# A change to a kernel

A Trainium2 kernel in raw Bass. Each change is traced through the code before it is run; then its result is given, and at the end why.

## The inputs

From the reference program:

~~~python
kernel_name = 'mk_seq_postln_d1_jaxref_r8_92af12'
~~~

The reference program's inputs, by name, type and shape:

~~~text
L0_attn_x: float32 [8, 1024, 128]
L0_attn_gamma: float32 [128]
L0_attn_beta: float32 [128]
L0_attn_f_in_w: float32 [512, 128]
L0_attn_f_conv_w: float32 [256, 1, 4]
L0_attn_f_conv_b: float32 [256]
L0_attn_f_xproj_w: float32 [40, 256]
L0_attn_f_dt_w: float32 [256, 8]
L0_attn_f_dt_b: float32 [256]
L0_attn_f_A_log: float32 [256, 16]
L0_attn_f_D: float32 [256]
L0_attn_f_out_w: float32 [128, 256]
L0_attn_b_in_w: float32 [512, 128]
L0_attn_b_conv_w: float32 [256, 1, 4]
L0_attn_b_conv_b: float32 [256]
L0_attn_b_xproj_w: float32 [40, 256]
L0_attn_b_dt_w: float32 [256, 8]
L0_attn_b_dt_b: float32 [256]
L0_attn_b_A_log: float32 [256, 16]
L0_attn_b_D: float32 [256]
L0_attn_b_out_w: float32 [128, 256]
L0_ffn_Wg: float32 [128, 8]
L0_ffn_bg: float32 [8]
L0_ffn_W0: float32 [8, 128, 512]
L0_ffn_b0: float32 [8, 512]
L0_ffn_W1: float32 [8, 128, 512]
L0_ffn_b1: float32 [8, 512]
L0_ffn_W2: float32 [8, 512, 128]
L0_ffn_b2: float32 [8, 128]
~~~

## The kernel

This version passes the check below. Parts that the changes do not touch are left out, as marked.

~~~python
from contextlib import ExitStack
import concourse.bass as bass
import numpy as np
from concourse import mybir
F32 = mybir.dt.float32
BF16 = mybir.dt.bfloat16
ALU = mybir.AluOpType
ACT = mybir.ActivationFunctionType
AX_X = mybir.AxisListType.X
EXP_LN_TABLES = "natural_log_exp_and_others"
B, L, D = 8, 1024, 128
P = 128
DI = 2 * D
NH = DI // P
N = 16
TAPS = 4
R = 8
CH = 512
NC = L // CH
BLK = L // P
CB = CH // P
NSEG = 2 * NC
STEPS = NSEG * N
# ... lines 24 to 31 stand in the diff
XR = 3 * BC + R
DIRS = ("f_", "b_")
C_SLOTS = 4
PREPARE = {0: ("u", 0), 1: ("u", 1), 8: ("xdbl", 0), 9: ("rest", 0),
           10: ("dt", 0), 11: ("dt", 1), 12: ("low", 0), 13: ("dtu", 0)}
Z_SLOTS = {6: 1, 23: 2, 38: 3, 53: 0}
FINISH = {1: ("gate", 0), 2: ("turn", 0), 3: ("turn", 1), 4: ("out", 0), 5: ("residual", 0)}
# ... lines 39 to 56 stand in the diff
    if local in FINISH:
        name, i = FINISH[local]
        tiles.append((name, (seg - 1) // NSEG, (seg - 1) % NSEG, i))
    if local in PREPARE:
        name, i = PREPARE[local]
        tiles.append((name, (seg + 1) // NSEG, (seg + 1) % NSEG, i))
        if name == "xdbl":
# ... lines 64 to 81 stand in the diff
        events.append(("z", 0 if s else 1, s, 0))
    if r == 0 and 0 <= u < UNITS:
        events.append(("gates", -1, u))
    if k in Z_SLOTS:
        s = Z_SLOTS[k]
        later.append(("z", 0 if s else 1, s, 1))
# ... lines 88 to 114 stand in the diff
    with ExitStack() as ctx:
        def sb(name, shape, dt=F32):
            return ctx.enter_context(nc.sbuf_tensor(name, shape, dt))
        def psum(name, shape, dt=F32):
            return ctx.enter_context(nc.psum_tensor(name, shape, dt))
        def sem(name):
            return ctx.enter_context(nc.semaphore(name))
        ident = sb("ident", [P, P])
        flip = sb("flip", [P, P])
        pick = sb("pick", [3 * BC, BC], BF16)
        prio = sb("prio", [P, E])
# ... lines 126 to 134 left out
        d_skip = sb("d_skip", [P, 2, NH])
        out_w = sb("out_w", [P, 2, NH, D])
        gamma = sb("gamma", [P, 1])
# ... lines 138 to 149 stand in the diff
        mean = sb("mean", [P, BLK])
        apart = sb("apart", [P, BLK])
        rstd = sb("rstd", [P, BLK])
        var = sb("var", [P, BLK])
        newton = sb("newton", [P, BLK])
        xnT = sb("xnT", [P, 2, TAPS - 1 + L])
        uc = sb("uc", [P, NH, CH])
        gate = sb("gate", [P, 2, CB, DI])
        parts = sb("parts", [3 * BC, 2, CH], BF16)
        rest = sb("rest", [P, CH])
# ... lines 160 to 163 left out
        du = sb("du", [P, NH, CH])
        decay = sb("decay", [P, 4, NH, CH])
        c_rep = sb("c_rep", [P, C_SLOTS, CH])
        drive = sb("drive", [P, 2, NH, CH])
        state = sb("state", [P, 4, NH, CH])
# ... lines 169 to 181 stand in the diff
        gap = sb("gap", [P, BLK])
        ratio = sb("ratio", [P, BLK])
# ... lines 184 to 198 stand in the diff
        stats_ready, var_ready, log_ready, root_ready = sem("stats_ready"), sem("var_ready"), sem("log_ready"), sem("root_ready")
        scratch_ready, scratch_free, chain = sem("scratch_ready"), sem("scratch_free"), sem("chain")
        xn_ready, taps_ready, uc_ready = sem("xn_ready"), sem("taps_ready"), sem("uc_ready")
        hi_ready, rest_ready, mid_ready, parts_ready = sem("hi_ready"), sem("rest_ready"), sem("mid_ready"), sem("parts_ready")
        exp_ready, soft_ready, dt_ready = sem("exp_ready"), sem("soft_ready"), sem("dt_ready")
        dtu_ready, du_ready = sem("dtu_ready"), sem("du_ready")
        b_ready, rows_stored = sem("b_ready"), sem("rows_stored")
        c_loaded = [sem(f"c_loaded_{i}") for i in range(C_SLOTS)]
        decay_ready, drive_ready, scan_ready = sem("decay_ready"), sem("drive_ready"), sem("scan_ready")
        summed_rows = sem("summed_rows")
# ... lines 209 to 218 stand in the diff
        def tile_wait(eng, b, tile):
            wait(eng, scratch_ready, tile_count(b, tile))
        def left_wait(eng, b, tile):
            wait(eng, scratch_free, tile_count(b, tile))
        def last_count(b, k):
            s, n = divmod(k, N)
            d, c = divmod(s, NC)
            return b * 2 * (NC - 1) * N + (d * (NC - 1) + c) * N + n + 1
# ... lines 227 to 232 left out
        for i, d in enumerate(DIRS):
# ... lines 234 to 243 left out
            ]
            for c in range(3):
                mamba_loads.append((xproj[:, i, :, c * BC:(c + 1) * BC],
# ... lines 247 to 257 stand in the diff
            sp.sem_inc(stored, 16)
            sp.dma_start(xn[:], x_rows[0]).then_inc(x_loaded, 16)
            for dst, src in mamba_loads:
                sp.dma_start(dst, src).then_inc(mamba_loaded, 16)
# ... lines 262 to 268 stand in the diff
                        s = arg[0]
                        sp.wait_ge(hi_ready, q * NSEG + s + 1)
                        if q * NSEG + s >= 2:
# ... lines 272 to 281 left out
                    elif name == "res_load" and b > 0:
                        sp.wait_ge(x1_ready, b)
                        sp.dma_start(res[:], x_rows[b]).then_inc(res_loaded, 16)
                    elif name == "xn_load":
                        tile_wait(sp, b, ("xnT", 1, 0, 2 * NC - 1))
# ... lines 287 to 295 stand in the diff
            claimed = []
            def claim(b):
                wait(pe, scratch_free, before(b, lambda i: len(tiles_of(i))) + len(claimed))
                claimed.append(b)
# ... lines 300 to 322 left out
            def scratch_tile(b, q, name, s, i):
# ... lines 324 to 364 left out
                elif name == "out":
                    claim(b)
                    for j in range(CB):
                        for h in range(NH):
                            mm = pe.matmul(scratch[:, j * D:(j + 1) * D], y_turn[:, h, j * P:(j + 1) * P],
                                           out_w[:, d, h, :], start=(h == 0), stop=(h == NH - 1))
                elif name == "x1T":
                    if i == 0:
# ... lines 373 to 420 stand in the diff
                    elif name == "sum":
                        sum_states(b, b + off, *arg)
# ... lines 423 to 434 stand in the diff
            iterations(iteration)
        @block.scalar
        def _(act):
# ... lines 438 to 448 left out
            def root(b, event):
                nth = before(b, lambda i: len(norms_of(i))) + norms_of(b).index(event)
                act.wait_ge(var_ready, nth + 1)
                act.activation(rstd[:], var[:], ACT.Ln).then_inc(log_ready, 1)
# ... lines 453 to 472 stand in the diff
                                   bias=beta[:], scale=gamma[:]).then_inc(scratch_free, 1)
                elif name == "u":
                    wait(act, dtu_ready, q * NSEG + s)
                    act.activation(uc[:, i, :], scratch[:], ACT.Identity,
                                   bias=conv_b[:, d, i:i + 1]).then_inc(scratch_free, 1)
# ... lines 478 to 489 left out
                elif name == "dt":
# ... lines 491 to 494 left out
                    if i == NH - 1:
                        left_wait(act, b, event)
                        act.activation(dt[:, s % 2], dt[:, s % 2], ACT.Exp, scale=-1.0).then_inc(exp_ready, 1)
                        act.wait_ge(exp_ready, q * NSEG + s + 1)
                        act.activation(dt[:, s % 2], dt[:, s % 2], ACT.Ln, bias=1.0).then_inc(soft_ready, 1)
# ... lines 500 to 506 stand in the diff
                    act.activation(x1T[:, i * CH:(i + 1) * CH], scratch[:], ACT.Copy).then_inc(scratch_free, 1)
# ... lines 508 to 517 stand in the diff
                for event in events_of(b):
                    name, off, *arg = event
                    if name == "decay":
                        decays(b + off, *arg)
                    elif name == "spread":
                        root(b, event)
                    elif name == "mid":
                        s = arg[0]
                        act.wait_ge(rest_ready, (b + off) * NSEG + s + 1)
                        act.activation(parts[BC:2 * BC, s % 2, :], rest[BC:2 * BC, :], ACT.Copy)
                        act.activation(mid[2 * BC:, :], rest[2 * BC:3 * BC, :], ACT.Copy).then_inc(mid_ready, 1)
                    elif name == "comb":
                        act.wait_ge(gap_ready, b + off + 1)
# ... lines 531 to 538 stand in the diff
            act.wait_ge(a_ready, 1)
            act.activation(a_neg[:], a_exp[:], ACT.Copy, scale=-1.0).then_inc(a_ready, 1)
            act.wait_ge(a_ready, 2)
# ... lines 542 to 570 stand in the diff
                if which == 0:
                    dve.wait_ge(x_loaded, 16 * (q + 1))
# ... lines 573 to 601 stand in the diff
                ins.then_inc(done, 1)
            def drive_step(q, k):
# ... lines 604 to 622 left out
            def times_u(q, s):
# ... lines 624 to 627 left out
                wait(dve, summed, q * STEPS + N * (s - 1) + 1)
                for h in range(NH):
                    ins = dve.tensor_scalar(du[:, h, :], uc[:, h, :], d_skip[:, s // NC, h:h + 1], None, ALU.mult)
# ... lines 631 to 686 stand in the diff
                    if name == "drive":
                        drive_step(q, *arg)
# ... lines 689 to 718 left out
                    elif name == "residual":
# ... lines 720 to 725 left out
                        dve.scalar_tensor_tensor(res[:, at:at + CB, :], res[:, at:at + CB, :], 1.0 if d else 2.0,
                                                 rest[:].rearrange("p (i e) -> p i e", i=CB), ALU.mult,
                                                 ALU.add).then_inc(summed_rows, 1)
                    elif name == "best":
# ... lines 730 to 744 stand in the diff
                dve.tensor_tensor(in_u[:, i], taps(i).rearrange("p e t -> p t e"),
                                  in_w[:, i:i + 1, 0:DI].to_broadcast([P, TAPS, DI]), ALU.mult).then_inc(taps_ready, 1)
# ... lines 747 to 769 left out
    rows = _np.arange(3 * BC)[:, None] % BC == _np.arange(BC)[None, :]
# ... lines 771 to 782 left out
~~~

## The check

Each version is built for the chip and then run in the instruction-level simulator with its race detector on. The run must end, and the outputs must be finite and agree with the reference within bounds. A version can fail by a data race, a semaphore race, a deadlock, NaN or inf, wrong values, a read of memory that it has not written, or a refusal by the build. The simulator fills memory that was never written with NaN and refuses most reads of bytes that still belong to an earlier tile.

## Change 1, to the kernel above

~~~diff
--- before.py
+++ after.py
@@ -24,8 +24,13 @@
 E = 8
 HID = 512
 HB = HID // P
-UNITS = NC * E
-SUBS = UNITS * HB
+TILES = 2 * BLK + E - 1
+UNITS = (TILES + 1) // 2
+SLOTS = TILES * P
+RING = 6
+TILE_DMAS = 5
+ROWS3 = 3 * HB
+BIAS = 3 * P
 EPS = 1e-5
 NEG = -3.0e38
 BC = 2 * N
@@ -39,18 +44,22 @@
 NEXT_NORM = {17: ("stats", 0), 18: ("spread", 0), 20: ("normal", 0), 29: ("xnT", 0), 30: ("xnT", 1),
              45: ("xnT", 2), 46: ("xnT", 3)}
 ROUTE = {6: ("stats", 1), 7: ("spread", 1), 8: ("normal", 1), 9: ("x1T", 0), 10: ("logits", 0), 11: ("best", 0),
-         12: ("comb", 0), 13: ("combT", 0), 14: ("b2", 0)}
-SECOND = ("x1T", "combT", "b2")
-OUT_NORM = {61: ("stats", 2), 62: ("spread", 2), 63: ("normal", 2)}
-FFN_FROM = 11
-SP_EVENTS = {2: ("store", -2), 12: ("res_load", 0), 52: ("xn_load", 2)}
+         12: ("comb", 0), 13: ("rank", 0)}
+SECOND = ("x1T",)
+OUT_NORM = {5: ("combine", 0), 9: ("stats", 2), 10: ("spread", 2), 12: ("normal", 2)}
+SCATTER = {15: 0, 16: 4, 17: 8, 18: 12}
+GATHER = {0: 0, 1: 4, 2: 8, 3: 12}
+FFN_FROM = 23
+SP_EVENTS = {14: ("store", -2), 12: ("res_load", 0), 52: ("xn_load", 2)}
 def slot_events(k):
     def at(step):
         return step // STEPS, step % STEPS
     seg, local = divmod(k, N)
     u, r = divmod(k - FFN_FROM, 3)
     events = [("c_load", *at(k + 3)), ("decay", *at(k + 2))]
-    hidden = [("hidden", -1, u * HB + j) for j in ((), (0, 1), (2, 3))[r] if 0 <= u < UNITS]
+    if k in GATHER:
+        events += [("gather", -2, GATHER[k] + j) for j in range(4)]
+    hidden = [("hidden", -1, 2 * u + j) for j in ((), (0,), (1,))[r] if 0 <= 2 * u + j < TILES]
     events += hidden
     events += [("drive", *at(k + 1)), ("scan", 0, k), ("sum", *at(k - 2))]
     tiles = []
@@ -64,18 +73,24 @@
             tiles.append(("rows_store", (seg + 1) // NSEG, (seg + 1) % NSEG, 0))
         if name == "dt" and i == 0:
             tiles.append(("mid", (seg + 1) // NSEG, (seg + 1) % NSEG, 0))
-    for table, off in ((NEXT_NORM, 1), (ROUTE, -1), (OUT_NORM, -1)):
+    for table, off in ((NEXT_NORM, 1), (ROUTE, -1), (OUT_NORM, -2)):
         if k in table:
             tiles.append((table[k][0], off, 0, table[k][1]))
     events += tiles
     if k in SP_EVENTS:
         events.append(SP_EVENTS[k])
-    for du, j in ((), ((-1, 2), (-1, 3)), ((0, 0), (0, 1)))[r]:
-        if 0 <= u + du < UNITS:
-            events.append(("down", -1, (u + du) * HB + j))
-    events += [("product",) + e[1:] for e in hidden]
-    if r == 1 and 0 <= u - 1 < UNITS:
-        events.append(("add", -1, u - 1))
+    if k in SCATTER:
+        events += [("scatter", -1, SCATTER[k] + j) for j in range(4)]
+    ahead, rest = divmod(k - FFN_FROM + 4, 3)
+    if rest == 0:
+        events += [("tile_load", -1, i) for i in (2 * ahead, 2 * ahead + 1) if 0 <= i < TILES]
+    if r == 0 and 0 <= u - 1 < UNITS:
+        events.append(("down", -1, u - 1))
+    if r == 1 and u == UNITS:
+        events.append(("y_last", -1))
+    if r == 2 and 0 <= u + 1 < UNITS:
+        events.append(("xT", -1, u + 1))
+    events += [("hg",) + e[1:] for e in hidden]
     later = [(e[0], e[1], e[2], 1) for e in tiles if e[0] in SECOND]
     if k in Z_SLOTS:
         s = Z_SLOTS[k]
@@ -88,27 +103,20 @@
     events.append(("b_row", *at(k + 2)))
     return events + later
 ITERATION = [e for k in range(STEPS) for e in slot_events(k)]
-SCRATCH_TILES = ("u", "z", "xdbl", "dt", "turn", "out", "xnT", "x1T", "logits", "combT", "b2")
-LINKS = {"spread": 2, "normal": 4, "stats": 0, "best": 12, "comb": 5}
+SCRATCH_TILES = ("u", "z", "xdbl", "dt", "turn", "out", "xnT", "x1T", "logits", "rank")
 def events_of(b):
-    return [e for e in ITERATION if not isinstance(b, int) or 0 <= b + e[1] < B]
+    return [e for e in ITERATION if 0 <= b + e[1] < B]
 def before(b, count):
-    if isinstance(b, int):
-        return sum(count(i) for i in range(-1, b))
-    return before(1, count) + (b - 1) * count(1)
+    return sum(count(i) for i in range(-1, b))
 def tiles_of(b):
     return [e for e in events_of(b) if e[0] in SCRATCH_TILES]
 def norms_of(b):
     return [e for e in events_of(b) if e[0] == "spread"]
 def iterations(do):
-    for b in range(-1, B + 1):
+    for b in range(-1, B + 2):
         do(b)
-FFN = [("g", HB * e[2] + j) if e[0] == "gates" else ("h", e[2]) for e in ITERATION
-       if e[0] in ("gates", "hidden") for j in range(HB if e[0] == "gates" else 1)]
-FFN_AT = {t: i for i, t in enumerate(FFN)}
-HG_SLOTS = 4
-FFN_BANKS = 3
-assert len(FFN) == 2 * SUBS
+def tiles_in(u):
+    return [i for i in (2 * u, 2 * u + 1) if i < TILES]
 def build(nc, a, out):
     x_rows = a["x"].rearrange("b (c p) d -> b p c d", p=P)
     out_rows = out.rearrange("b (c p) d -> b p c d", p=P)
@@ -138,12 +146,13 @@
         beta = sb("beta", [P, 1])
         wg = sb("wg", [P, E])
         bg = sb("bg", [P, E])
-        w0 = sb("w0", [P, E, HID])
-        w1 = sb("w1", [P, E, HID])
-        w2 = sb("w2", [P, E, HB, D])
-        b0 = sb("b0", [P, E, HB])
-        b1 = sb("b1", [P, E, HB])
-        b2 = sb("b2", [E, D])
+        ones = sb("ones", [P, P], BF16)
+        earlier = sb("earlier", [P, P], BF16)
+        which = sb("which", [ROWS3, HB * P], BF16)
+        steps = sb("steps", [P, BLK])
+        ones_f = sb("ones_f", [P, E])
+        tile_no = sb("tile_no", [P, TILES])
+        wide = sb("wide", [P, HB * P], BF16)
         xn = sb("xn", [P, BLK, D])
         res = sb("res", [P, BLK, D])
         stats = sb("stats", [P, BLK, 6])
@@ -169,13 +178,11 @@
         last = sb("last", [P, N, NH])
         one = sb("one", [P, NH])
         y_turn = du
-        x1 = sb("x1", [P, BLK, D])
-        x1T = sb("x1T", [P, L])
+        x1 = sb("x1", [P, 2, BLK, D])
         logits = sb("logits", [P, BLK, E])
         work = sb("work", [P, BLK, E])
         first = sb("first", [P, BLK, E])
         second = sb("second", [P, BLK, E])
-        comb = sb("comb", [P, BLK, E])
         m1 = sb("m1", [P, BLK])
         m2 = sb("m2", [P, BLK])
         vmax = sb("vmax", [P, BLK])
@@ -184,15 +191,41 @@
         wsum = sb("wsum", [P, BLK])
         weight1 = sb("weight1", [P, BLK])
         weight2 = sb("weight2", [P, BLK])
-        combT = uc[0:E].rearrange("e h t -> e (h t)")
-        g_act = sb("g_act", [P, 2, HB, CH])
-        hg = sb("hg", [P, HG_SLOTS, CH])
+        chosen = sb("chosen", [P, BLK, E], BF16)
+        over = sb("over", [P, E, BLK])
+        ntiles = sb("ntiles", [P, E])
+        ends = sb("ends", [P, E])
+        begins = sb("begins", [P, E])
+        passed = sb("passed", [P, TILES, E])
+        expert_f = sb("expert_f", [P, TILES])
+        expert = sb("expert", [P, TILES], mybir.dt.int32)
+        place = sb("place", [P, BLK, E])
+        slots_f = sb("slots_f", [P, 2, BLK])
+        slots = sb("slots", [P, 2 * BLK], mybir.dt.uint32)
+        w0 = sb("w0", [P, RING, HID])
+        w1 = sb("w1", [P, RING, HID])
+        w2 = sb("w2", [P, RING, HB, D])
+        bias = sb("bias", [ROWS3, RING, BIAS], BF16)
+        raw = w0[0:3 * 32].rearrange("p r h -> p (r h)").rearrange("p (e c) -> p e c", e=E)
+        cut, half = (w1[0:3 * 32, 3 * i:3 * i + 3, :].bitcast(BF16).rearrange("p r h -> p (r h)")
+                     .rearrange("p (e c) -> p e c", e=E) for i in range(2))
+        xs = sb("xs", [P, RING, D])
+        xsT = sb("xsT", [P, 2, 2, P])
+        g_act = sb("g_act", [P, 2, HB * P])
+        hg = sb("hg", [P, 2, HB * P])
+        ys = sb("ys", [P, 2, 2, D])
+        y_back = sb("y_back", [P, 2 * BLK, D])
+        x1T = y_back[:, 0:BLK, :].rearrange("p i d -> p (i d)")
         b_rep = psum("b_rep", [P, CH])
         scratch = psum("scratch", [P, CH])
         y_acc = psum("y_acc", [P, CB, DI])
-        ffn_in = psum("ffn_in", [P, FFN_BANKS, CH])
-        ffn_out = psum("ffn_out", [P, CB, D])
+        ffn_g = psum("ffn_g", [P, 2, HB * P])
+        ffn_h = psum("ffn_h", [P, HB * P])
+        ffn_out = psum("ffn_out", [P, 4, P])
         bc_rows = nc.dram_tensor("bc_rows", [2, BC, CH], F32).ap()
+        x_sorted = nc.dram_tensor("x_sorted", [SLOTS, D], F32).ap()
+        y_sorted = nc.dram_tensor("y_sorted", [SLOTS, D], F32).ap()
+        bias_rows = nc.dram_tensor("bias_rows", [E, ROWS3, BIAS], BF16).ap()
         mamba_loaded, ffn_loaded = sem("mamba_loaded"), sem("ffn_loaded")
         x_loaded, res_loaded, rows_ready, stored = (sem(n) for n in ("x_loaded", "res_loaded", "rows_ready", "stored"))
         a_ready, one_ready, pad_ready = sem("a_ready"), sem("one_ready"), sem("pad_ready")
@@ -209,10 +242,18 @@
         last_ready, ch_ready, summed, gated = sem("last_ready"), sem("ch_ready"), sem("summed"), sem("gated")
         x1_ready, gap_ready, ratio_ready, comb_ready = (
             sem(n) for n in ("x1_ready", "gap_ready", "ratio_ready", "comb_ready"))
-        tile_ready, g_ready, hg_ready, hg_used, unit_added = (
-            sem(n) for n in ("tile_ready", "g_ready", "hg_ready", "hg_used", "unit_added"))
+        chosen_ready, slots_ready, scattered, gathered, combined = (
+            sem(n) for n in ("chosen_ready", "slots_ready", "scattered", "gathered", "combined"))
+        tile_loaded = [sem(f"tile_loaded_{i}") for i in range(RING)]
+        y_stored = [sem(f"y_stored_{i}") for i in range(2)]
+        xT_ready, xT_copied, gate_ready, g_ready, h_ready, hg_ready, down_ready, y_ready = (
+            sem(n) for n in ("xT_ready", "xT_copied", "gate_ready", "g_ready", "h_ready", "hg_ready", "down_ready",
+                             "y_ready"))
+        raw_loaded, cut_ready, rest_cut, half_ready, low_cut, bias_stored, zeroed = (
+            sem(n) for n in ("raw_loaded", "cut_ready", "rest_cut", "half_ready", "low_cut", "bias_stored", "zeroed"))
+        consts_ready = sem("consts_ready")
         def wait(eng, s, value):
-            if not (isinstance(value, int) and value <= 0):
+            if value > 0:
                 eng.wait_ge(s, value)
         def tile_count(b, tile):
             return before(b, lambda i: len(tiles_of(i))) + tiles_of(b).index(tile) + 1
@@ -247,11 +288,16 @@
                                     a[d + "xproj_w"][:, R:R + BC].rearrange("(h p) r -> p h r", p=P)))
         ffn_loads = [
             (wg[:], a["Wg"]), (bg[:], a["bg"].rearrange("(o e) -> o e", o=1).to_broadcast([P, E])),
-            (w0[:], a["W0"].rearrange("e d h -> d e h")), (w1[:], a["W1"].rearrange("e d h -> d e h")),
-            (w2[:], a["W2"].rearrange("e (j p) d -> p e j d", p=P)),
-            (b0[:], a["b0"]), (b1[:], a["b1"]),
-            (b2[:], a["b2"]),
         ]
+        raw_loads = []
+        for g in range(3):
+            raw_loads += [
+                (raw[32 * g + j:32 * g + j + 1, :, i * P:(i + 1) * P],
+                 a[name].rearrange("p e (o j) -> o j e p", o=1)[:, j])
+                for i, name in enumerate(("b1", "b0")) for j in range(HB)]
+            raw_loads.append((raw[32 * g:32 * g + 1, :, 2 * P:], a["b2"].rearrange("(o e) d -> o e d", o=1)))
+        def tile_index(q, i):
+            return q * TILES + i
         block = ctx.enter_context(nc.Block())
         @block.sync
         def _(sp):
@@ -262,7 +308,33 @@
             sp.dma_start(res[:], x_rows[0]).then_inc(res_loaded, 16)
             for dst, src in ffn_loads:
                 sp.dma_start(dst, src).then_inc(ffn_loaded, 16)
-            for b in range(-1, B + 1):
+            sp.wait_ge(consts_ready, 2)
+            for dst, src in raw_loads:
+                sp.dma_start(dst, src).then_inc(raw_loaded, 16)
+            sp.dma_start(x_sorted.rearrange("(i p) d -> p i d", p=P),
+                         y_back[:, 0:1, :].to_broadcast([P, TILES, D])).then_inc(zeroed, 16)
+            def tile_load(q, i):
+                at = tile_index(q, i)
+                slot = at % RING
+                if i == 0:
+                    sp.wait_ge(scattered, 16 * 2 * BLK * (q + 1))
+                    sp.wait_ge(slots_ready, q + 1)
+                    if q == 0:
+                        sp.wait_ge(bias_stored, 16 * 3)
+                if at >= RING:
+                    sp.wait_ge(down_ready, at - RING + 1)
+                e = sp.value_load(expert[0:1, i:i + 1], min_val=0, max_val=E - 1)
+                sp.dma_start(xs[:, slot, :], x_sorted[i * P:(i + 1) * P, :]).then_inc(tile_loaded[slot], 16)
+                sp.dma_start(w1[:, slot, :], a["W1"][bass.ds(e, 1), :, :].rearrange("o d h -> d (o h)")).then_inc(tile_loaded[slot], 16)
+                sp.dma_start(bias[:, slot, :], bias_rows[bass.ds(e, 1), :, :].rearrange("o r c -> r (o c)")).then_inc(tile_loaded[slot], 16)
+                sp.dma_start(w0[:, slot, :], a["W0"][bass.ds(e, 1), :, :].rearrange("o d h -> d (o h)")).then_inc(tile_loaded[slot], 16)
+                sp.dma_start(w2[:, slot], a["W2"][bass.ds(e, 1), :, :].rearrange("o (j p) d -> p (o j) d", p=P)).then_inc(tile_loaded[slot], 16)
+            def y_store(q, u):
+                n = len(tiles_in(u))
+                sp.wait_ge(y_ready, q * UNITS + u + 1)
+                sp.dma_start(y_sorted[2 * u * P:(2 * u + n) * P, :].rearrange("(i p) d -> p i d", p=P),
+                             ys[:, u % 2, 0:n]).then_inc(y_stored[u % 2], 16)
+            for b in range(-1, B + 2):
                 for name, off, *arg in events_of(b):
                     q = b + off
                     if name == "rows_store":
@@ -287,9 +359,18 @@
                         sp.dma_start(xn[:], x_rows[b + 2]).then_inc(x_loaded, 16)
                     elif name == "store":
                         sp.wait_ge(rows_ready, q + 1)
-                        sp.dma_start(out_rows[q], x1[:]).then_inc(stored, 16)
-            sp.wait_ge(rows_ready, B)
-            sp.dma_start(out_rows[B - 1], x1[:]).then_inc(stored, 16)
+                        sp.dma_start(out_rows[q], x1[:, q % 2]).then_inc(stored, 16)
+                    elif name == "tile_load":
+                        tile_load(q, *arg)
+                    elif name == "hidden" and arg[0] % 2 == 0 and arg[0]:
+                        y_store(q, arg[0] // 2 - 1)
+                    elif name == "y_last":
+                        y_store(q, UNITS - 1)
+                if b == 0:
+                    sp.wait_ge(low_cut, 1)
+                    for g in range(3):
+                        sp.dma_start(bias_rows.rearrange("e (j g) c -> g j e c", g=3)[g],
+                                     cut[32 * g:32 * g + HB]).then_inc(bias_stored, 16)
             sp.wait_ge(stored, 16 * (B + 1))
         @block.tensor
         def _(pe):
@@ -373,48 +454,63 @@
                         pe.wait_ge(x1_ready, q + 1)
                     claim(b)
                     for j in range(CB):
-                        mm = pe.transpose(scratch[:, j * P:(j + 1) * P], x1[:, i * CB + j, :], ident[:])
+                        mm = pe.transpose(scratch[:, j * P:(j + 1) * P], x1[:, q % 2, i * CB + j, :], ident[:])
                 elif name == "logits":
                     claim(b)
                     for j in range(BLK):
                         mm = pe.matmul(scratch[:, j * E:(j + 1) * E], x1T[:, j * P:(j + 1) * P], wg[:],
                                        start=True, stop=True)
-                elif name == "combT":
-                    if i == 0:
-                        pe.wait_ge(comb_ready, q + 1)
+                elif name == "rank":
+                    pe.wait_ge(chosen_ready, q + 1)
                     claim(b)
-                    for j in range(CB):
-                        mm = pe.matmul(scratch[0:E, j * P:(j + 1) * P], comb[:, i * CB + j, :], ident[:],
-                                       start=True, stop=True)
-                elif name == "b2":
-                    claim(b)
-                    for j in range(CB):
-                        r = i * CB + j
-                        mm = pe.matmul(scratch[:, j * D:(j + 1) * D], combT[:, r * P:(r + 1) * P], b2[:],
-                                       start=True, stop=True)
+                    pe.matmul(scratch[:, 0:BLK * E], earlier[:], chosen[:].rearrange("p i e -> p (i e)"),
+                              start=True, stop=False, skip_group_check=True)
+                    for j in range(BLK):
+                        mm = pe.matmul(scratch[:, (j + 1) * E:(BLK + 1) * E], ones[:],
+                                       chosen[:, j:j + 1, :].to_broadcast([P, BLK - j, E]), start=False,
+                                       stop=(j == BLK - 1), skip_group_check=True)
                 mm.then_inc(scratch_ready, 1)
-            def ffn_tile(q, kind, sub):
-                at = FFN_AT[(kind, sub)]
-                if at >= FFN_BANKS:
-                    old = FFN[at - FFN_BANKS]
-                    pe.wait_ge(g_ready if old[0] == "g" else hg_ready, q * SUBS + old[1] + 1)
-                u, j = divmod(sub, HB)
-                c, e = divmod(u, E)
-                pe.matmul(ffn_in[:, at % FFN_BANKS, :], (w1 if kind == "g" else w0)[:, e, j * P:(j + 1) * P],
-                          x1T[:, c * CH:(c + 1) * CH], start=True, stop=True).then_inc(tile_ready, 1)
-            def down(q, sub):
-                u, j = divmod(sub, HB)
-                pe.wait_ge(hg_ready, q * SUBS + sub + 1)
-                if j == 0 and u:
-                    wait(pe, unit_added, q * UNITS + u)
-                for i in range(CB):
-                    mm = pe.matmul(ffn_out[:, i, :], hg[:, sub % HG_SLOTS, i * P:(i + 1) * P], w2[:, u % E, j, :],
-                                   start=(j == 0 and i == 0), stop=(j == HB - 1), skip_group_check=True)
-                mm.then_inc(hg_used, 1)
+            def sorted_T(q, u):
+                if u or q:
+                    pe.wait_ge(y_ready, q * UNITS + u - 1)
+                for i in tiles_in(u):
+                    at = tile_index(q, i)
+                    pe.wait_ge(tile_loaded[at % RING], 16 * TILE_DMAS * (at // RING + 1))
+                    mm = pe.transpose(ffn_out[:, i % 2, :], xs[:, at % RING, :], ident[:])
+                mm.then_inc(xT_ready, 1)
+            def hidden_tile(q, i, bank, w, part):
+                slot = tile_index(q, i) % RING
+                pe.matmul(bank, bias[:, slot, part * P:(part + 1) * P], which[:], start=True, stop=False,
+                          skip_group_check=True)
+                for j in range(HB):
+                    mm = pe.matmul(bank[:, j * P:(j + 1) * P], w[:, slot, j * P:(j + 1) * P],
+                                   xsT[:, i // 2 % 2, i % 2, :], start=False, stop=(j == HB - 1),
+                                   skip_group_check=True)
+                return mm
+            def gates(q, u):
+                pe.wait_ge(xT_copied, q * UNITS + u + 1)
+                for i in tiles_in(u):
+                    wait(pe, g_ready, tile_index(q, i) - 1)
+                    hidden_tile(q, i, ffn_g[:, i % 2, :], w1, 0).then_inc(gate_ready, 1)
+            def hidden(q, i):
+                wait(pe, hg_ready, tile_index(q, i))
+                hidden_tile(q, i, ffn_h[:], w0, 1).then_inc(h_ready, 1)
+            def down(q, u):
+                wait(pe, y_ready, q * UNITS + u)
+                for i in tiles_in(u):
+                    slot = tile_index(q, i) % RING
+                    pe.wait_ge(hg_ready, tile_index(q, i) + 1)
+                    pe.matmul(ffn_out[:, 2 + i % 2, :], wide[0:ROWS3, 0:P], bias[:, slot, 2 * P:], start=True, stop=False,
+                              skip_group_check=True)
+                    for j in range(HB):
+                        mm = pe.matmul(ffn_out[:, 2 + i % 2, :], hg[:, i % 2, j * P:(j + 1) * P], w2[:, slot, j, :],
+                                       start=False, stop=(j == HB - 1), skip_group_check=True)
+                    mm.then_inc(down_ready, 1)
             def iteration(b):
                 claimed.clear()
                 if b == 1:
                     pe.wait_ge(ffn_loaded, 16 * len(ffn_loads))
+                    pe.wait_ge(consts_ready, 3)
                 for name, off, *arg in events_of(b):
                     if name == "b_row":
                         b_row(b + off, *arg)
@@ -423,12 +519,13 @@
                     elif name in SCRATCH_TILES:
                         scratch_tile(b, b + off, name, *arg)
                     elif name == "gates":
-                        for j in range(HB):
-                            ffn_tile(b + off, "g", arg[0] * HB + j)
+                        gates(b + off, *arg)
                     elif name == "hidden":
-                        ffn_tile(b + off, "h", *arg)
+                        hidden(b + off, *arg)
                     elif name == "down":
                         down(b + off, *arg)
+                    elif name == "xT":
+                        sorted_T(b + off, *arg)
             pe.wait_ge(mamba_loaded, 16 * len(mamba_loads))
             pe.wait_ge(taps_ready, 2)
             pe.wait_ge(pad_ready, 1)
@@ -453,20 +550,28 @@
                 act.wait_ge(log_ready, nth + 1)
                 act.activation(rstd[:], rstd[:], ACT.Exp, scale=-0.5).then_inc(root_ready, 1)
             def gates(q, u):
-                if u >= 2:
-                    wait(act, hg_ready, q * SUBS + (u - 1) * HB)
-                for j in range(HB):
-                    at = FFN_AT[("g", u * HB + j)]
-                    act.wait_ge(tile_ready, q * 2 * SUBS + at + 1)
-                    act.activation(g_act[:, u % 2, j, :], ffn_in[:, at % FFN_BANKS, :], ACT.Silu,
-                                   bias=b1[:, u % E, j:j + 1]).then_inc(g_ready, 1)
+                for i in tiles_in(u):
+                    at = tile_index(q, i)
+                    wait(act, hg_ready, at - 1)
+                    act.wait_ge(gate_ready, at + 1)
+                    act.activation(g_act[:, i % 2, :], ffn_g[:, i % 2, :], ACT.Silu).then_inc(g_ready, 1)
                 if FFN_FROM + 3 * u not in Z_SLOTS:
                     exp_ln_tables()
+            def sorted_T(q, u):
+                n = len(tiles_in(u))
+                act.wait_ge(xT_ready, q * UNITS + u + 1)
+                act.activation(xsT[:, u % 2, 0:n], ffn_out[:, 0:n, :], ACT.Copy).then_inc(xT_copied, 1)
+            def down(q, u):
+                n = len(tiles_in(u))
+                act.wait_ge(down_ready, tile_index(q, tiles_in(u)[-1]) + 1)
+                wait(act, y_stored[u % 2], 16 * (q * (UNITS // 2) + u // 2))
+                act.activation(ys[:, u % 2, 0:n], ffn_out[:, 2:2 + n, :], ACT.Copy).then_inc(y_ready, 1)
             def scratch_tile(b, q, event):
                 name, off, s, i = event
                 d, c = divmod(s, NC)
-                if name != "b2":
-                    tile_wait(act, b, event)
+                if name == "rank":
+                    return
+                tile_wait(act, b, event)
                 if name == "xnT":
                     t0 = TAPS - 1 + (i % NC) * CH
                     act.activation(xnT[:, i // NC, t0:t0 + CH], scratch[:], ACT.Identity,
@@ -500,7 +605,7 @@
                 elif name == "turn":
                     act.activation(y_turn[:, i, :], scratch[:], ACT.Copy).then_inc(scratch_free, 1)
                 elif name == "out":
-                    if not isinstance(b, int) or b < B:
+                    if b < B:
                         act.wait_ge(rows_stored, 16 * (q * NSEG + s + 2))
                     act.activation(rest[:], scratch[:], ACT.Copy).then_inc(scratch_free, 1)
                 elif name == "x1T":
@@ -508,10 +613,12 @@
                 elif name == "logits":
                     act.activation(logits[:], scratch[:, 0:BLK * E].rearrange("p (i e) -> p i e", i=BLK),
                                    ACT.Copy).then_inc(scratch_free, 1)
-                elif name == "combT":
-                    if not isinstance(b, int) or b < B:
-                        wait(act, dtu_ready, b * NSEG + 2)
-                    act.activation(combT[:, i * CH:(i + 1) * CH], scratch[0:E, :], ACT.Copy).then_inc(scratch_free, 1)
+            def bias_parts():
+                act.wait_ge(raw_loaded, 16 * len(raw_loads))
+                act.activation(cut[:], raw[:], ACT.Copy).then_inc(cut_ready, 1)
+                act.wait_ge(rest_cut, 1)
+                act.activation(cut[32:64], raw[32:64], ACT.Copy)
+                act.activation(half[64:96], raw[64:96], ACT.Copy).then_inc(half_ready, 1)
             def iteration(b):
                 if b == 1:
                     act.wait_ge(ffn_loaded, 16 * len(ffn_loads))
@@ -531,8 +638,14 @@
                         act.activation(ratio[:], gap[:], ACT.Exp).then_inc(ratio_ready, 1)
                     elif name == "gates":
                         gates(b + off, *arg)
+                    elif name == "xT":
+                        sorted_T(b + off, *arg)
+                    elif name == "down":
+                        down(b + off, *arg)
                     elif name in SCRATCH_TILES:
                         scratch_tile(b, b + off, event)
+                if b == -1:
+                    bias_parts()
             act.wait_ge(mamba_loaded, 16 * len(mamba_loads))
             exp_ln_tables()
             act.activation(a_exp[:], a_log[:], ACT.Exp).then_inc(a_ready, 1)
@@ -542,29 +655,60 @@
             iterations(iteration)
         @block.gpsimd
         def _(pool):
+            def times_c(b, k):
+                s, n = divmod(k, N)
+                pool.wait_ge(scan_ready, b * STEPS + k + 1)
+                pool.wait_ge(c_loaded[k % C_SLOTS], 16 * (STEPS // C_SLOTS * b + k // C_SLOTS + 1))
+                if s % NC < NC - 1:
+                    pool.tensor_tensor(last[:, n, :], state[:, k % 4, :, CH - 1], one[:],
+                                       ALU.mult).then_inc(last_ready, 1)
+                    pool.wait_ge(last_ready, last_count(b, k))
+                pool.tensor_tensor(state[:, k % 4], state[:, k % 4],
+                                   c_rep[:, k % 4:k % 4 + 1, :].to_broadcast([P, NH, CH]),
+                                   ALU.mult).then_inc(ch_ready, 1)
+            def scatter(q, j):
+                if j == 0:
+                    pool.wait_ge(slots_ready, q + 1)
+                    pool.wait_ge(zeroed, 16)
+                pool.indirect_dma_start(x_sorted, bass.IndirectOffsetOnAxis(ap=slots[:, j:j + 1], axis=0),
+                                        x1[:, q % 2, j % BLK, :], None).then_inc(scattered, 16)
+            def gather(q, j):
+                if j == 0:
+                    for i in range(2):
+                        pool.wait_ge(y_stored[i], 16 * (UNITS // 2) * (q + 1))
+                pool.indirect_dma_start(y_back[:, j, :], None, y_sorted,
+                                        bass.IndirectOffsetOnAxis(ap=slots[:, j:j + 1], axis=0)).then_inc(gathered, 16)
+            def iteration(b):
+                for name, off, *arg in events_of(b):
+                    if name == "scan":
+                        times_c(b + off, *arg)
+                    elif name == "scatter":
+                        scatter(b + off, *arg)
+                    elif name == "gather":
+                        gather(b + off, *arg)
             pool.memset(one[:], 1.0).then_inc(one_ready, 1)
-            pool.wait_ge(one_ready, 1)
-            for b in range(B):
-                for k in range(STEPS):
-                    s, n = divmod(k, N)
-                    pool.wait_ge(scan_ready, b * STEPS + k + 1)
-                    pool.wait_ge(c_loaded[k % C_SLOTS], 16 * (STEPS // C_SLOTS * b + k // C_SLOTS + 1))
-                    if s % NC < NC - 1:
-                        pool.tensor_tensor(last[:, n, :], state[:, k % 4, :, CH - 1], one[:],
-                                           ALU.mult).then_inc(last_ready, 1)
-                        pool.wait_ge(last_ready, last_count(b, k))
-                    pool.tensor_tensor(state[:, k % 4], state[:, k % 4],
-                                       c_rep[:, k % 4:k % 4 + 1, :].to_broadcast([P, NH, CH]),
-                                       ALU.mult).then_inc(ch_ready, 1)
+            pool.memset(raw[:], 0.0).then_inc(consts_ready, 1)
+            pool.memset(y_back[:, 0, :], 0.0).then_inc(consts_ready, 1)
+            pool.memset(ones_f[:], 1.0).then_inc(one_ready, 1)
+            pool.memset(ones[:], 1.0).then_inc(one_ready, 1)
+            pool.memset(wide[:], 1.0).then_inc(one_ready, 1)
+            pool.iota(steps[:], [[P, BLK]], base=0, channel_multiplier=0, allow_small_or_imprecise_dtypes=True)
+            pool.iota(tile_no[:], [[1, TILES]], base=0, channel_multiplier=0, allow_small_or_imprecise_dtypes=True)
+            pool.wait_ge(one_ready, 4)
+            pool.affine_select(earlier[:], ones[:], [[1, P]], ALU.is_gt, 0.0, base=0, channel_multiplier=-1)
+            pool.affine_select(which[:], wide[0:ROWS3, :], [[-3, HB], [0, P]], ALU.is_ge, 0.0, base=0,
+                               channel_multiplier=1).then_inc(one_ready, 1)
+            pool.wait_ge(one_ready, 5)
+            pool.affine_select(which[:], which[:], [[3, HB], [0, P]], ALU.is_ge, 0.0, base=2,
+                               channel_multiplier=-1).then_inc(consts_ready, 1)
+            iterations(iteration)
         @block.vector
         def _(dve):
             linked = [0]
-            def links(b):
-                return sum(LINKS.get(e[0], 0) for e in events_of(b))
-            def link(b, ins):
+            def link(ins):
                 linked[0] += 1
                 ins.then_inc(chain, 1)
-                dve.wait_ge(chain, before(b, links) + linked[0])
+                dve.wait_ge(chain, linked[0])
             def spread_over(v):
                 return v[:].rearrange("p (i o) -> p i o", o=1).to_broadcast([P, BLK, E])
             def stats_of(b, q, which):
@@ -573,29 +717,31 @@
                 elif which == 1:
                     dve.wait_ge(summed_rows, (q + 1) * NSEG)
                 else:
-                    dve.wait_ge(unit_added, (q + 1) * UNITS)
+                    dve.wait_ge(combined, q + 1)
+                src = (xn[:], res[:], x1[:, q % 2])[which]
                 for i in range(BLK):
-                    ins = dve.bn_stats(stats[:, i, :], (xn, res, x1)[which][:, i, :])
+                    ins = dve.bn_stats(stats[:, i, :], src[:, i, :])
                 ins.then_inc(stats_ready, 1)
             def spread(b, event):
                 nth = before(b, lambda i: len(norms_of(i))) + norms_of(b).index(event)
                 dve.wait_ge(stats_ready, nth + 1)
                 dve.tensor_tensor(mean[:], stats[:, :, 1], stats[:, :, 4], ALU.add)
                 dve.tensor_tensor(apart[:], stats[:, :, 1], stats[:, :, 4], ALU.subtract)
-                link(b, dve.tensor_tensor(var[:], stats[:, :, 2], stats[:, :, 5], ALU.add))
+                link(dve.tensor_tensor(var[:], stats[:, :, 2], stats[:, :, 5], ALU.add))
                 dve.tensor_scalar(mean[:], mean[:], 0.5, None, ALU.mult)
                 dve.tensor_scalar(var[:], var[:], 1.0 / D, EPS, ALU.mult, ALU.add)
-                link(b, dve.scalar_tensor_tensor(apart[:], apart[:], 0.25, apart[:], ALU.mult, ALU.mult))
+                link(dve.scalar_tensor_tensor(apart[:], apart[:], 0.25, apart[:], ALU.mult, ALU.mult))
                 dve.tensor_tensor(var[:], var[:], apart[:], ALU.add).then_inc(var_ready, 1)
             def normal(b, q, which, nth):
                 dve.wait_ge(root_ready, nth + 1)
-                link(b, dve.tensor_tensor(newton[:], var[:], rstd[:], ALU.mult))
-                link(b, dve.tensor_tensor(newton[:], newton[:], rstd[:], ALU.mult))
-                link(b, dve.tensor_scalar(newton[:], newton[:], -0.5, 1.5, ALU.mult, ALU.add))
-                link(b, dve.tensor_tensor(rstd[:], rstd[:], newton[:], ALU.mult))
-                src, dst, done = ((xn, xn, xn_ready), (res, x1, x1_ready), (x1, x1, rows_ready))[which]
-                if which == 1:
-                    dve.wait_ge(stored, 16 * (q + 1))
+                link(dve.tensor_tensor(newton[:], var[:], rstd[:], ALU.mult))
+                link(dve.tensor_tensor(newton[:], newton[:], rstd[:], ALU.mult))
+                link(dve.tensor_scalar(newton[:], newton[:], -0.5, 1.5, ALU.mult, ALU.add))
+                link(dve.tensor_tensor(rstd[:], rstd[:], newton[:], ALU.mult))
+                x1q = x1[:, q % 2]
+                src, dst, done = ((xn[:], xn[:], xn_ready), (res[:], x1q, x1_ready), (x1q, x1q, rows_ready))[which]
+                if which == 1 and q > 1:
+                    dve.wait_ge(stored, 16 * q)
                 for i in range(BLK):
                     ins = dve.tensor_scalar(dst[:, i, :], src[:, i, :], mean[:, i:i + 1], rstd[:, i:i + 1],
                                             ALU.subtract, ALU.mult)
@@ -631,56 +777,73 @@
                 ins.then_inc(du_ready, 1)
                 dve.wait_ge(dt_ready, q * NSEG + s + 1)
                 dve.tensor_tensor(dtu[:, s % 2], dt[:, s % 2], uc[:], ALU.mult).then_inc(dtu_ready, 1)
-            def hidden(q, sub):
-                u, j = divmod(sub, HB)
-                at = FFN_AT[("h", sub)]
-                dve.wait_ge(tile_ready, q * 2 * SUBS + at + 1)
-                dve.wait_ge(g_ready, q * SUBS + sub + 1)
-                if sub >= HG_SLOTS:
-                    wait(dve, hg_used, q * SUBS + sub + 1 - HG_SLOTS)
-                dve.scalar_tensor_tensor(hg[:, sub % HG_SLOTS, :], ffn_in[:, at % FFN_BANKS, :], b0[:, u % E, j:j + 1],
-                                         g_act[:, u % 2, j, :], ALU.add, ALU.mult).then_inc(hg_ready, 1)
-            def add_unit(b, q, u):
-                c, e = divmod(u, E)
-                dve.wait_ge(hg_used, q * SUBS + HB * (u + 1))
-                if u:
-                    wait(dve, unit_added, q * UNITS + u)
-                else:
-                    left_wait(dve, b, ("b2", -1, 0, 1))
-                for i in range(CB):
-                    r = c * CB + i
-                    ins = dve.scalar_tensor_tensor(x1[:, r, :], ffn_out[:, i, :], comb[:, r, e:e + 1], x1[:, r, :],
-                                                   ALU.mult, ALU.add)
-                ins.then_inc(unit_added, 1)
+            def hidden(q, i):
+                at = tile_index(q, i)
+                dve.wait_ge(h_ready, at + 1)
+                dve.wait_ge(g_ready, at + 1)
+                wait(dve, down_ready, at - 1)
+                dve.tensor_tensor(hg[:, i % 2, :], ffn_h[:], g_act[:, i % 2, :], ALU.mult).then_inc(hg_ready, 1)
+            def combine(q):
+                dve.wait_ge(gathered, 16 * 2 * BLK * (q + 1))
+                for c, w in enumerate((weight1, weight2)):
+                    for i in range(BLK):
+                        ins = dve.scalar_tensor_tensor(x1[:, q % 2, i, :], y_back[:, c * BLK + i, :], w[:, i:i + 1],
+                                                       x1[:, q % 2, i, :], ALU.mult, ALU.add)
+                    if c == 0:
+                        link(ins)
+                ins.then_inc(combined, 1)
+            def slots_of(b, q, event):
+                tile_wait(dve, b, event)
+                link(dve.tensor_tensor(over[:], scratch[:, BLK * E:(BLK + 1) * E].rearrange("p (e o) -> p e o", o=1)
+                                       .to_broadcast([P, E, BLK]), steps[:].rearrange("p (o i) -> p o i", o=1)
+                                       .to_broadcast([P, E, BLK]), ALU.is_gt))
+                link(dve.tensor_reduce(ntiles[:], over[:], AX_X, ALU.add))
+                link(dve.tensor_tensor_scan(ends[:], ones_f[:], ntiles[:], 0.0, ALU.mult, ALU.add))
+                link(dve.tensor_tensor(begins[:], ends[:], ntiles[:], ALU.subtract))
+                dve.scalar_tensor_tensor(place[:], begins[:].rearrange("p (o e) -> p o e", o=1).to_broadcast([P, BLK, E]),
+                                         float(P), scratch[:, 0:BLK * E].rearrange("p (i e) -> p i e", i=BLK),
+                                         ALU.mult, ALU.add).then_inc(scratch_free, 1)
+                link(dve.tensor_tensor(passed[:], tile_no[:].rearrange("p (i o) -> p i o", o=1).to_broadcast([P, TILES, E]),
+                                       ends[:].rearrange("p (o e) -> p o e", o=1).to_broadcast([P, TILES, E]), ALU.is_ge))
+                link(dve.tensor_reduce(expert_f[:], passed[:], AX_X, ALU.add))
+                dve.tensor_scalar(expert[:], expert_f[:], float(E - 1), None, ALU.min)
+                left_wait(dve, b, event)
+                dve.tensor_tensor(first[:], first[:], place[:], ALU.mult)
+                link(dve.tensor_tensor(second[:], second[:], place[:], ALU.mult))
+                dve.tensor_reduce(slots_f[:, 0, :], first[:], AX_X, ALU.add)
+                link(dve.tensor_reduce(slots_f[:, 1, :], second[:], AX_X, ALU.add))
+                dve.tensor_copy(slots[:], slots_f[:].rearrange("p c i -> p (c i)")).then_inc(slots_ready, 1)
             def first_best(b, of, best, mask):
-                link(b, dve.tensor_reduce(best[:], of[:], AX_X, ALU.max))
-                link(b, dve.tensor_tensor(mask[:], of[:], spread_over(best), ALU.is_equal))
-                link(b, dve.tensor_tensor(mask[:], mask[:], prio[:].rearrange("p (o e) -> p o e", o=1)
+                link(dve.tensor_reduce(best[:], of[:], AX_X, ALU.max))
+                link(dve.tensor_tensor(mask[:], of[:], spread_over(best), ALU.is_equal))
+                link(dve.tensor_tensor(mask[:], mask[:], prio[:].rearrange("p (o e) -> p o e", o=1)
                                           .to_broadcast([P, BLK, E]), ALU.mult))
-                link(b, dve.tensor_reduce(vmax[:], mask[:], AX_X, ALU.max))
-                link(b, dve.tensor_tensor(mask[:], mask[:], spread_over(vmax), ALU.is_equal))
+                link(dve.tensor_reduce(vmax[:], mask[:], AX_X, ALU.max))
+                link(dve.tensor_tensor(mask[:], mask[:], spread_over(vmax), ALU.is_equal))
             def best_two(b):
                 left_wait(dve, b, ("logits", -1, 0, 0))
-                link(b, dve.tensor_tensor(logits[:], logits[:], bg[:].rearrange("p (o e) -> p o e", o=1)
+                link(dve.tensor_tensor(logits[:], logits[:], bg[:].rearrange("p (o e) -> p o e", o=1)
                                           .to_broadcast([P, BLK, E]), ALU.add))
                 first_best(b, logits, m1, first)
-                link(b, dve.scalar_tensor_tensor(work[:], first[:], NEG, logits[:], ALU.mult, ALU.add))
+                link(dve.scalar_tensor_tensor(work[:], first[:], NEG, logits[:], ALU.mult, ALU.add))
                 first_best(b, work, m2, second)
                 dve.tensor_tensor(gap[:], m2[:], m1[:], ALU.subtract).then_inc(gap_ready, 1)
+                dve.tensor_tensor(chosen[:], first[:], second[:], ALU.add).then_inc(chosen_ready, 1)
             def shares(b, q):
                 dve.wait_ge(ratio_ready, q + 1)
-                link(b, dve.tensor_scalar(wsum[:], ratio[:], 1.0, None, ALU.add))
-                link(b, dve.reciprocal(weight1[:], wsum[:]))
-                link(b, dve.tensor_tensor(weight2[:], weight1[:], ratio[:], ALU.mult))
-                link(b, dve.tensor_tensor(first[:], first[:], spread_over(weight1), ALU.mult))
-                link(b, dve.tensor_tensor(second[:], second[:], spread_over(weight2), ALU.mult))
-                dve.tensor_tensor(comb[:], first[:], second[:], ALU.add).then_inc(comb_ready, 1)
-            def scratch_rows(i):
-                return scratch[:].rearrange("p (i e) -> p i e", i=i)
+                link(dve.tensor_scalar(wsum[:], ratio[:], 1.0, None, ALU.add))
+                link(dve.reciprocal(weight1[:], wsum[:]))
+                link(dve.tensor_tensor(weight2[:], weight1[:], ratio[:], ALU.mult))
+            def bias_parts():
+                dve.wait_ge(cut_ready, 1)
+                dve.tensor_tensor(raw[32:64], raw[32:64], cut[32:64], ALU.subtract)
+                dve.tensor_tensor(raw[64:96], raw[64:96], cut[64:96], ALU.subtract).then_inc(rest_cut, 1)
+                dve.wait_ge(half_ready, 1)
+                dve.tensor_tensor(cut[64:96], raw[64:96], half[64:96], ALU.subtract).then_inc(low_cut, 1)
             def iteration(b):
-                linked[0] = 0
                 if b == 1:
                     dve.wait_ge(ffn_loaded, 16 * len(ffn_loads))
+                    dve.wait_ge(consts_ready, 3)
                 for event in events_of(b):
                     name, off, *arg = event
                     q = b + off
@@ -730,15 +893,14 @@
                         best_two(b)
                     elif name == "comb":
                         shares(b, q)
-                    elif name == "b2":
-                        tile_wait(dve, b, event)
-                        rows = x1[:, arg[1] * CB:(arg[1] + 1) * CB, :]
-                        dve.tensor_tensor(rows, scratch_rows(CB), rows, ALU.add).then_inc(scratch_free, 1)
-                    elif name == "product":
+                    elif name == "rank":
+                        slots_of(b, q, event)
+                    elif name == "hg":
                         hidden(q, *arg)
-                    elif name == "add":
-                        add_unit(b, q, *arg)
-                assert not isinstance(b, int) or linked[0] == links(b), (linked, links(b))
+                    elif name == "combine":
+                        combine(q)
+                if b == -1:
+                    bias_parts()
             dve.memset(xnT[:, :, 0:TAPS - 1], 0.0).then_inc(pad_ready, 1)
             dve.wait_ge(mamba_loaded, 16 * len(mamba_loads))
             for i in range(2):
~~~

### Trace

1. Diff hunks in order.
   - Constants: TILES = 2*8+8-1 = 23, UNITS = 12, SLOTS = 2944, RING = 6, ROWS3 = 12, BIAS = 384.
   - Schedule: FFN_FROM 23. New events `gather`, `scatter`, `tile_load`, `xT`, `y_last`, `hg`, `combine`. `down` is now per unit.
   - Helpers: iterations run -1..B+1, with `tiles_in`.
   - SBUF: weight rings replace the full weights, x1 is doubled, `raw`/`cut`/`half` alias w0/w1, x1T aliases y_back.
   - PSUM: ffn_g (2 banks), ffn_h (1), ffn_out [P,4,128] (1).
   - DRAM: x_sorted, y_sorted, bias_rows. Many new semaphores.
   - SP: bias loads, zeroing of x_sorted, tile loads, y stores.
   - PE: rank, sorted_T, hidden_tile, gates, hidden, down.
   - ACT: gates, xT copy, ys copy, bias_parts.
   - Pool: constants, scatter, gather.
   - DVE: slots_of, combine, hg, one running chain counter.

2. Schedule by hand. `u, r = divmod(k - 23, 3)`.
   - At k=22, u=-1 and r=2, which gives xT(0). gates(0) falls at k=23, hidden(0) at k=24, hidden(1) and xT(1) at k=25, down(0) and gates(1) at k=26.
   - Last: gates(11) k=56, hidden(22) k=57, down(11) k=59, y_last k=60. All lie below STEPS=64.
   - tile_load: `k-23+4` is a multiple of 3 at k=19 (tiles 0,1), then 22, 25, 28, up to k=52 (tile 22). Tile 6 loads at k=28 after `down_ready >= 1`; down(0) is at k=26. The ring does not block itself.

3. PSUM size: b_rep 1, scratch 1, y_acc 4*256*4 = 4 KiB = 2, ffn_g 2, ffn_h 1, ffn_out 1, so 8 banks. It fits exactly. SBUF: w0, w1 and w2 go from 16 KiB to 12 KiB each and g_act from 16 to 4 KiB; x1 and y_back each add about 4 KiB net of x1T. The total does not grow.

4. Bias path. raw rows outside the 4 loaded rows per group are zeroed by Pool, and SP waits `consts_ready, 2`. ACT rounds to cut, DVE subtracts, ACT waits `rest_cut`, DVE waits `half_ready` and raises `low_cut`. SP waits low_cut and stores rows 3j+g. `which` selects 3h <= p <= 3h+2, so three bf16 parts sum per block. Tile 0 of q=0 waits `bias_stored, 48` before overwriting the aliased rings. This closes.

5. Slots. rank uses a strict `earlier` triangle plus ones for later blocks; columns 64:72 hold totals. `over` counts thresholds 0,128,..., giving the ceiling. Sum of ceilings is at most 16+7 = 23, so slots stay in bounds. Is `slots` overwritten before gather(q) has used it? combine at k=5 waits `gathered, 16*16*(q+1)`, and slots_of runs on the same DVE queue at k=13. That order holds. y_stored counts: 6 units of each parity, and gather waits 16*6*(q+1) on each, so that closes too.

6. ffn_out, the one bank shared by two purposes. Columns 0:2 receive transposes and 2:4 receive down products. Each block is 512 B, so all four share one 2 KiB bank. The Trainium skill (PSUM) says that any two of TensorE write and ScalarE read on one bank and quadrant collide, even at disjoint columns.
   - First direction: PE transposes against ACT's ys copy. sorted_T(u) waits `y_ready, q*UNITS + u - 1`, so ys copies 0..u-2 are done, and down(u-1) is issued later. Covered.
   - Second direction: ACT's xT copy against PE's down. Is it ordered?

7. Event order in one slot with r=0: `down` is appended directly after scatter and tile_load; `gates` is appended later. PE therefore issues down(u-1) before gates(u), and the only PE wait on the copy is `pe.wait_ge(xT_copied, q*UNITS + u + 1)` in gates(u).
   - Trip at k=25/26: PE issues hidden(1), then the transposes of xT(1), incrementing xT_ready to 2. ACT then reads `ffn_out[:, 0:n, :]`.
   - At k=26 PE reaches down(0): `wait(y_ready, 0)` is skipped for q=0, then `hg_ready >= 1` and `>= 2`.
   - hg(1) on DVE waits `h_ready >= 2`, `g_ready >= 2` and nothing later. hidden(1) was issued before xT(1), and g_ready 2 comes from gates(0) at k=23. None passes through the ACT copy of xT(1).
   - So PE can write bank ffn_out with `start=True` while ACT reads columns 0:2.

8. Could another PE wait between these points order it? sum waits on Pool's product of an earlier step, whose decay ACT made two or more slots earlier. At k=25 local 9 is `rest`, no scratch tile. At k=26 local 10 is `dt`, whose claim needs scratch_free of xdbl from k=24, before the xT copy in ACT's queue. The bodies of b_row, sum and dt are partly left out, but their named inputs belong to earlier work. The same pair recurs at k=28/29 through k=55/56, with q > 0 waiting `y_ready` only for down(u-2), an ACT copy before xT(u). No printed line closes it.

9. x1T aliasing y_back. The zeroing DMA reads `y_back[:, 0:1, :]` and raises zeroed. The only printed wait is Pool's, in scatter at k=15 of b=1. ACT writes x1T, hence y_back block 0, at k=9 of b=1. Is that write after the read? SP issues the DMA early without waiting on it, and the Trainium skill (DMA) leaves completion to the semaphore. The write is far later in time, yet no printed semaphore orders it. This is a second unordered pair.

10. Remaining places. x1[:, q%2]: normal waits `stored, 16*q`; with one initial credit that covers stores through q-2. xsT[u%2]: reuse passes through the PE queue, since the transposes of unit u follow both hidden matmuls of u-2, and hg_ready of u-2 was met by down(u-2). ys[u%2]: waits y_stored for u-2. hg[i%2]: waits `down_ready, at-1`. These close.

11. Weighing. Arithmetic and progress trace through. Two accesses lack order: the xT copy against down in the ffn_out bank, met first among the FFN slots and repeated for each later unit, and the zeroing DMA read against x1T. Both are of one kind. The overlap in time is possible rather than certain, since DVE's queue delays hg. The forecast is an unordered access, with the bank conflict in ffn_out as the leading fault.

Verdict before the run: it fails with a data race (chance of passing: 32 in 100).

### Result

The version was refused by the build.

~~~text
ValueError: Your last dimension for in_b1 ap.ap=[[4, 8], [32, 128]] isn't contiguous! This results in O(n) DMAs for 1 element each. Fix or silence with `dma_start(..., allow_slow_non_contiguous=True)` or `with nc.allow_non_contiguous_dma(reason=...)`, which add [1, 1] padding
  line 942, in kernel: build(nc, args, out)
  line 302, in build: @block.sync
  line 313, in _: sp.dma_start(dst, src).then_inc(raw_loaded, 16)
~~~

## Trying a fix

The message refuses a source AP on `in_b1`, `[[4, 8], [32, 128]]`. The old load into `b0`, `[P, E, HB]`, gives `b1` steps 32, 4 and 1. The change's `rearrange("p e (o j) -> o j e p")` and `[:, j]` leave 8 experts at step 4 and put 128 partitions last at step 32: one element per run. The `b0` loads share the expression and fault. Silencing the message would keep those runs, so this try turns the axis on chip. This repair reads `b1` and `b0` with `HB` last, then fills the same rows of `raw`. The rings and four FFN banks are idle then: zero-padded columns in `w2`, multiplied by `ident`, land on rows 0, 32 and 64 plus `j`, and ACT copies them to `raw` before `cut`.

~~~diff
--- before.py
+++ after.py
@@ -208,4 +208,5 @@
         bias = sb("bias", [ROWS3, RING, BIAS], BF16)
         raw = w0[0:3 * 32].rearrange("p r h -> p (r h)").rearrange("p (e c) -> p e c", e=E)
+        padded = w2[:, 0:3].rearrange("p r j d -> p (r j d)").rearrange("p (n c) -> p n c", n=2 * E)
         cut, half = (w1[0:3 * 32, 3 * i:3 * i + 3, :].bitcast(BF16).rearrange("p r h -> p (r h)")
                      .rearrange("p (e c) -> p e c", e=E) for i in range(2))
@@ -223,4 +224,6 @@
         ffn_h = psum("ffn_h", [P, HB * P])
         ffn_out = psum("ffn_out", [P, 4, P])
+        bias_banks = (ffn_g[0:3 * 32, 0, :], ffn_g[0:3 * 32, 1, :], ffn_h[0:3 * 32, :],
+                      ffn_out[0:3 * 32].rearrange("p i t -> p (i t)"))
         bc_rows = nc.dram_tensor("bc_rows", [2, BC, CH], F32).ap()
         x_sorted = nc.dram_tensor("x_sorted", [SLOTS, D], F32).ap()
@@ -253,4 +256,5 @@
             sem(n) for n in ("raw_loaded", "cut_ready", "rest_cut", "half_ready", "low_cut", "bias_stored", "zeroed"))
         consts_ready = sem("consts_ready")
+        bias_turned, raw_ready = sem("bias_turned"), sem("raw_ready")
         def wait(eng, s, value):
             if value > 0:
@@ -293,7 +297,6 @@
         for g in range(3):
             raw_loads += [
-                (raw[32 * g + j:32 * g + j + 1, :, i * P:(i + 1) * P],
-                 a[name].rearrange("p e (o j) -> o j e p", o=1)[:, j])
-                for i, name in enumerate(("b1", "b0")) for j in range(HB)]
+                (padded[:, i * E:(i + 1) * E, 32 * g:32 * g + HB], a[name])
+                for i, name in enumerate(("b1", "b0"))]
             raw_loads.append((raw[32 * g:32 * g + 1, :, 2 * P:], a["b2"].rearrange("(o e) d -> o e d", o=1)))
         def tile_index(q, i):
@@ -309,5 +312,5 @@
             for dst, src in ffn_loads:
                 sp.dma_start(dst, src).then_inc(ffn_loaded, 16)
-            sp.wait_ge(consts_ready, 2)
+            sp.wait_ge(consts_ready, 3)
             for dst, src in raw_loads:
                 sp.dma_start(dst, src).then_inc(raw_loaded, 16)
@@ -511,5 +514,5 @@
                 if b == 1:
                     pe.wait_ge(ffn_loaded, 16 * len(ffn_loads))
-                    pe.wait_ge(consts_ready, 3)
+                    pe.wait_ge(consts_ready, 4)
                 for name, off, *arg in events_of(b):
                     if name == "b_row":
@@ -527,4 +530,11 @@
                     elif name == "xT":
                         sorted_T(b + off, *arg)
+                if b == -1:
+                    pe.wait_ge(raw_loaded, 16 * len(raw_loads))
+                    for n in range(2 * E):
+                        j = n % HB
+                        mm = pe.matmul(bias_banks[n // HB][:, j * P:(j + 1) * P], padded[:, n, :], ident[:],
+                                       start=True, stop=True)
+                    mm.then_inc(bias_turned, 1)
             pe.wait_ge(mamba_loaded, 16 * len(mamba_loads))
             pe.wait_ge(taps_ready, 2)
@@ -616,4 +626,11 @@
             def bias_parts():
                 act.wait_ge(raw_loaded, 16 * len(raw_loads))
+                act.wait_ge(bias_turned, 1)
+                for n in range(4):
+                    i, h = divmod(n, 2)
+                    ins = act.activation(raw[:, h * HB:(h + 1) * HB, i * P:(i + 1) * P],
+                                         bias_banks[n].rearrange("p (e t) -> p e t", e=HB), ACT.Copy)
+                ins.then_inc(raw_ready, 1)
+                act.wait_ge(raw_ready, 1)
                 act.activation(cut[:], raw[:], ACT.Copy).then_inc(cut_ready, 1)
                 act.wait_ge(rest_cut, 1)
@@ -689,4 +706,5 @@
             pool.memset(one[:], 1.0).then_inc(one_ready, 1)
             pool.memset(raw[:], 0.0).then_inc(consts_ready, 1)
+            pool.memset(padded, 0.0).then_inc(consts_ready, 1)
             pool.memset(y_back[:, 0, :], 0.0).then_inc(consts_ready, 1)
             pool.memset(ones_f[:], 1.0).then_inc(one_ready, 1)
@@ -844,5 +862,5 @@
                 if b == 1:
                     dve.wait_ge(ffn_loaded, 16 * len(ffn_loads))
-                    dve.wait_ge(consts_ready, 3)
+                    dve.wait_ge(consts_ready, 4)
                 for event in events_of(b):
                     name, off, *arg = event
~~~

The DMA now reads `b1` and `b0` with a unit last step of four elements, and sixteen `ident` products fill exactly four banks. `bias_stored` already orders all staging before the first tile load. The new risks are the moved `consts_ready` counts and AP handling. The pairs of trace steps 7 to 9 remain, and dynamic expert loads may raise another build refusal. These hidden faults weigh more than the staging itself. Chance of passing: 50 in 100.

The patched version failed with a data race.

~~~text
PsumBankConflict: PSUM bank conflict (core 0): Activation READ(ffn_out) and the earlier PE WRITE(ffn_out) both use PSUM bank 7, partitions 0-31, and nothing orders them: the earlier instruction is PE instruction #1145 and engine Activation is only synchronized with PE instructions through #1130. Two engines may not access one 2048-byte PSUM bank within the same 32-partition quadrant at the same time, reads included and whether or not their bytes overlap (here partitions 0-127 on PE and 0-127 on Activation): the bank is one single-ported RAM per partition and the hardware does not arbitrate. On trn2 the NEFF runs to completion and NRT reports TRAINIUM_NC_ERROR_TYPE_PSUM_COLLISION (NRT_EXEC_COMPLETED_WITH_ERR, code 1004), a colliding read can return corrupted data and a colliding Activation or DVE write is mostly dropped; measured for every pairing of a PE write, an Activation read or write and a DVE read or write in one block, clean across quadrants and across banks. Order the two with a semaphore wait, or put them on different banks. (neuron-cc's scheduler fences such pairs, in a pas
~~~

### A second try, on top of the first

The run shows the first fault gone; one that it hid now shows. Bank 7 is `ffn_out`: PE instruction 1145 writes it, ACT reads it, and ACT knows PE only through 1130. Trace steps 6 to 8 named this pair. PE issues the transposes of `xT(u+1)`, then `down(u)`; ACT's copy into `xsT` waits only `xT_ready`, so the products may write meanwhile. `down(u)` therefore has to wait for copy u+1: `q * UNITS + u + 2`, capped at `UNITS` for unit 11. ACT issues that copy before its own `down(u)`, so nothing circles. The other direction holds, since transposes wait `y_ready`. The message's cut end adds no needed number. For trace step 9's pair, the `x1T` copy now waits `zeroed` before overwriting `y_back`.

~~~diff
--- before.py
+++ after.py
@@ -501,4 +501,5 @@
             def down(q, u):
                 wait(pe, y_ready, q * UNITS + u)
+                pe.wait_ge(xT_copied, q * UNITS + min(u + 2, UNITS))
                 for i in tiles_in(u):
                     slot = tile_index(q, i) % RING
@@ -620,4 +621,5 @@
                     act.activation(rest[:], scratch[:], ACT.Copy).then_inc(scratch_free, 1)
                 elif name == "x1T":
+                    act.wait_ge(zeroed, 16)
                     act.activation(x1T[:, i * CH:(i + 1) * CH], scratch[:], ACT.Copy).then_inc(scratch_free, 1)
                 elif name == "logits":
~~~

Each `down(u)` now follows the last ACT read of transposed columns, and the existing `y_ready` waits cover the ys copy, so bank 7 alternates in order. The added waits target increments issued earlier in ACT's and SP's queues, so a deadlock is unlikely. `ffn_g` and `ffn_h` already wait for their readers. What remains is a later hidden fault in scatter, gather or the slot arithmetic. Chance of passing: 72 in 100.

The patched version passed the check.

The pass confirms two repairs: turning `b1` and `b0` on chip for the refused loads, and the `xT_copied` wait for bank 7. The version was not run on a chip. Products lose their overlap with the next unit's copy. No run tested the `zeroed` wait alone. "since transposes wait `y_ready`" fails at u = 0, q > 0: that wait misses copy 11, and `tile_loaded` supplies the order.

## Why change 1 failed

In this raw Bass kernel the build refuses a DMA whose last dimension is not contiguous, unless the kernel allows it explicitly, as the message says. The Trainium skill (DMA) gives the cost of such a pattern, one descriptor per element. Loading both biases whole kept this before. The second rule, from the Trainium skill (PSUM), is that a TensorE write and a ScalarE read must be ordered per bank and quadrant. Before, DVE was the reader of `ffn_out`, and `unit_added` held back the next unit's products.

On a chip. The build refuses this version, so no program exists and nothing reaches a chip.

The trace in hindsight. Step 4 went wrong. It followed `raw` from the zeroing memset to the cuts and never opened the loads, assuming that `a[name].rearrange("p e (o j) -> o j e p", o=1)[:, j]` was an ordinary DMA. Writing out its steps from the [P, E, HB] shape would have exposed the last dimension.

Steps 6 to 8 found another fault, and the run after the first try confirmed it: a conflict in the `ffn_out` bank. The build's refusal had hidden it. The patched version passes with a wait on `xT_copied` in `down`.

Step 6's "Covered" is too quick for u = 0 and q > 0. There the wait reaches only q*12 - 1, and down(11) was issued earlier. The `tile_loaded` wait supplies the order, through `scattered` and the preceding `gather` waits on `y_stored`.

Step 10's reason for `hg[i%2]` has the same gap at tile 0 of q > 0. With 23 tiles, tile 22 of the previous q used the same half of `hg`, and `down_ready, at-1` does not count its products. The `h_ready` wait closes it, since PE issues that hidden tile after `down(11)`.

Step 9's pair was never reported. Within one ring a later packet's write comes after an earlier packet's read, so later DMAs from SP, once waited for, may already order the zeroing read before the `x1T` copy. That rests on how the packets spread over the rings. The patched version waits on `zeroed` directly, but whether the pair was a fault is not shown here.

To carry over. When a change adds a DMA whose DRAM side is a rearranged slice, write the element step of every dimension from the array's stored shape. Check that the last one is 1 on both sides, or that the kernel allows the slow pattern explicitly, before tracing semaphores.
